# A change to a kernel

A Trainium2 kernel in raw Bass. Each change is traced through the code before it is run; then its result is given, and at the end why.

## The inputs

From the reference program:

~~~python
kernel_name = 'mk_flamingo_gated_d2_seqx_r4_a4b20e'
~~~

The reference program's inputs, by name, type and shape:

~~~text
x: float32 [16, 256, 256]
ctx_1024: float32 [16, 256, 256]
itok_BxSx2_0_63: int32 [16, 256, 2]
mask_Bx1xSxS2_ik1: int32 [16, 1, 256, 256]
g_xattn: float32 [2]
g_ffn: float32 [2]
L0_xattn_Wq: float32 [256, 256]
L0_xattn_bq: float32 [256]
L0_xattn_Wk: float32 [256, 256]
L0_xattn_bk: float32 [256]
L0_xattn_Wv: float32 [256, 256]
L0_xattn_bv: float32 [256]
L0_xattn_Wp: float32 [256, 256]
L0_xattn_bp: float32 [256]
L0_ffn_gate_w: float32 [8, 256]
L0_ffn_gate_bias: float32 [8]
L0_ffn_w1: float32 [8, 512, 256]
L0_ffn_w2: float32 [8, 256, 512]
L0_ffn_w3: float32 [8, 512, 256]
L0_ffn_sw1: float32 [512, 256]
L0_ffn_sw2: float32 [256, 512]
L0_ffn_sw3: float32 [512, 256]
L1_xattn_W_q: float32 [256, 1024]
L1_xattn_b_q: float32 [1024]
L1_xattn_W_k: float32 [256, 1024]
L1_xattn_b_k: float32 [1024]
L1_xattn_W_v: float32 [256, 1024]
L1_xattn_b_v: float32 [1024]
L1_xattn_W_o: float32 [1024, 256]
L1_xattn_b_o: float32 [256]
L1_ffn_clip_x: float32 [1]
L1_ffn_clip_down: float32 [1]
L1_ffn_w_gate: float32 [704, 256]
L1_ffn_w_up: float32 [704, 256]
L1_ffn_w_down: float32 [256, 704]
~~~

## The kernel

This version passes the check below. Parts that the changes do not touch are left out, as marked.

~~~python
import concourse.bass as bass
from concourse import mybir
from contextlib import ExitStack
import math
import numpy as np
F32 = mybir.dt.float32
F16 = mybir.dt.float16
BF16 = mybir.dt.bfloat16
I32 = mybir.dt.int32
U32 = mybir.dt.uint32
ACT = mybir.ActivationFunctionType
ALU = mybir.AluOpType
AX = mybir.AxisListType
B, S, D = 16, 256, 256
P = 128
TILES = B * S // P
KD = D // P
H = 16
EPS = 1e-5
ROUND = 1.5 * 2.0 ** 23
class Counter:
    def __init__(self, sem, per, start=1):
        self.sem, self.per, self.start = sem, per, start
    def wait(self, eng, b, k):
        eng.wait_ge(self.sem, b * self.per + k + self.start)
class Chain:
    def __init__(self, sem, per):
        self.sem, self.per = sem, per
    def begin(self, b):
        self.b, self.k = b, 0
    def link(self, eng, ins):
        self.k += 1
        ins.then_inc(self.sem, 1)
        eng.wait_ge(self.sem, self.b * self.per + self.k)
    def end(self):
        assert self.k == self.per, (self.k, self.per)
class Scope:
    taken = []
    def __init__(self, nc, ctx, tag):
        self.nc, self.ctx, self.tag = nc, ctx, tag
    def sb(self, name, shape, dt=F32):
        return self.ctx.enter_context(self.nc.sbuf_tensor(f"{self.tag}_{name}", shape, dt))
    def ps(self, name, shape, dt=F32):
        return self.ctx.enter_context(self.nc.psum_tensor(f"{self.tag}_{name}", shape, dt))
    def sem(self, name):
        sem = self.nc.alloc_semaphore(f"{self.tag}_{name}")
        Scope.taken.append(sem)
        return sem
    def counter(self, name, per, start=1):
        sig = Counter(self.sem(name), per, start)
        if start:
            self.nc.sync.sem_inc(sig.sem, start)
        return sig
    def chain(self, name, per):
        return Chain(self.sem(name), per)
def end_of_part(nc):
    nc.clear_and_free_semaphores(list(Scope.taken))
    Scope.taken.clear()
    nc.all_engine_barrier()
def three_products(nc, out, a_hi, a_lo, b_hi, b_lo, chunks):
    n = 0
    last = None
    for kt in range(chunks):
        for a, b in ((a_hi, b_hi), (a_hi, b_lo), (a_lo, b_hi)):
            last = nc.tensor.matmul(out, a(kt), b(kt), start=(n == 0), stop=(n == 3 * chunks - 1))
            n += 1
    return last
# ... lines 68 to 77 left out
    cs = s.sb("cs", [P, TILES, 2, 4])
# ... lines 79 to 116 left out
            def link(ins):
                ch.link(dve, ins)
# ... lines 119 to 151 left out
def tile_stats(nc, X, st, t):
    return nc.vector.bn_stats(st[:, bass.ds(t, 1), :].rearrange("p a s -> p (a s)"), X[:, bass.ds(t, 1), :].rearrange("p a d -> p (a d)"))
def layernorm_stats(nc, ctx, tag, X, st, mean, rstd, whole=False):
# ... lines 155 to 159 left out
    stats_done, steps, var_ready, root_ready = s.sem("stats_done"), s.sem("steps"), s.sem("var_ready"), s.sem("root_ready")
# ... lines 161 to 171 left out
            def link(ins):
                ch.link(dve, ins)
# ... lines 174 to 191 left out
def load_split(nc, ctx, tag, jobs, width, beside=None):
    s = Scope(nc, ctx, tag)
    NS = min(len(jobs), 4)
    stage = [s.sb(f"stage{i}", [P, width]) for i in range(NS)]
# ... lines 196 to 225 left out
        for plan in plans:
# ... lines 227 to 230 left out
    def run(steps_front, steps_back):
        for k in range(max(len(steps_front), len(steps_back))):
            if k < len(steps_front):
                steps_front[k]()
            if k < len(steps_back):
                steps_back[k]()
# ... lines 237 to 243 left out
def attention0(nc, ctx, X, mean, rstd, ctxT_d, w_d, bias_d, consts):
# ... lines 245 to 247 left out
    W = {n: (s.sb(f"w{n}h", [P, KD * D], F16), s.sb(f"w{n}l", [P, KD * D], F16)) for n in "qkvp"}
# ... lines 249 to 251 left out
    Wv = {n: tuple(t[:].rearrange("p (k n) -> p k n", k=KD) for t in W[n]) for n in "qkvp"}
    GW = 64
    MROW = 32
    PAIRS = H // 2
# ... lines 256 to 258 left out
    xh, xl = s.sb("xh", [P, KD, S], F16), s.sb("xl", [P, KD, S], F16)
# ... lines 260 to 276 left out
    pF = [s.ps(f"pF{i}", [P, 512]) for i in range(2)]
# ... lines 278 to 283 left out
    consts_in, cleared, keys_cleared = s.sem("consts_in"), s.sem("cleared"), s.sem("keys_cleared")
    ctx_in, ctx_hi, ctx_lo = s.counter("ctx_in", 16), s.counter("ctx_hi", 1), s.counter("ctx_lo", 1)
    xn_ready, x_hi, x_lo = s.counter("xn_ready", 1), s.counter("x_hi", 1), s.counter("x_lo", 1)
# ... lines 287 to 299 left out
    TURNS, AHEAD = 14, 7
    def front_order(steps, scores, last, ahead=[]):
# ... lines 302 to 306 left out
    with nc.Block() as block:
# ... lines 308 to 447 left out
            def front(b, par):
                def inputs():
                    f_full.wait(act, b, 1)
                    nc.scalar.activation(xh[:].rearrange("p k t -> p (k t)"), pF[0][:], ACT.Copy).then_inc(x_hi.sem, 1)
                def k_copies():
                    for q in range(4):
                        f_full.wait(act, b, 5 + q)
                        for h in range(2):
                            last = nc.scalar.activation(K32[par][h][64 * h:64 * h + 64, 2 * q:2 * q + 2, :].rearrange("p a t -> p (a t)"),
                                                        K_BANKS[q][64 * h:64 * h + 64, :], ACT.Copy)
                        last.then_inc(k32_ready.sem, 1)
                def q32_copies():
                    for q in range(4):
                        f_full.wait(act, b, 11 + q)
                        nc.scalar.activation(Q32[par][:, 2 * q:2 * q + 2, :].rearrange("p a t -> p (a t)"), Q32_BANKS[q],
                                             ACT.Copy).then_inc(q32_ready.sem, 1)
                return front_order([inputs, none, k_copies], None, q32_copies, ahead(b))
            def back(b, par):
                def exps(p2):
                    pv_full.wait(act, b, max(p2 // 2 - 1, 0))
                    for h in (2 * p2, 2 * p2 + 1):
                        t_full.wait(act, b, h + 1)
                        nc.scalar.activation(PT[h % 8][:], pT[h % 2][:], ACT.Exp, scale=float(dh) ** -0.5).then_inc(p_ready.sem, 1)
                def finish():
                    g_full.wait(act, b, 3)
                    nc.scalar.activation(oh[:].rearrange("p k t -> p (k t)"), pG[:], ACT.Copy).then_inc(o_hi.sem, 1)
                return back_order(exps, None, 0, [none, finish, none])
# ... lines 475 to 477 left out
        def _(dve):
# ... lines 479 to 495 left out
                def link(ins):
                    front_steps.link(dve, ins)
# ... lines 498 to 565 left out
            def back(b, par):
# ... lines 567 to 583 left out
                def residual():
# ... lines 585 to 590 left out
                    back_steps.end()
                return back_order(None, out, 0, [normalise, low, residual])
# ... lines 593 to 599 stand in the diff
    INNER = H * dh
    PAIRS = H // 2
# ... lines 602 to 621 stand in the diff
    bo = s.sb("bo", [P, D])
    ctxin = s.sb("ctxin", [P, KD, S])
    ch, cl = [s.sb(f"ch{i}", [P, KD, S], F16) for i in range(2)], [s.sb(f"cl{i}", [P, KD, S], F16) for i in range(2)]
    xn = s.sb("xn", [P, 2, D])
    xh, xl = s.sb("xh", [P, KD, S], F16), s.sb("xl", [P, KD, S], F16)
    maskin = s.sb("maskin", [P, 2, S], I32)
    maskq = [s.sb(f"maskq{i}", [P, 2, S], BF16) for i in range(2)]
    k32, q32 = [s.sb(f"k32{i}", [P, 2, S]) for i in range(2)], [s.sb(f"q32{i}", [P, 2, S]) for i in range(2)]
    QN, KN = [s.sb(f"QN{i}", [P, PAIRS, S], F16) for i in range(2)], [s.sb(f"KN{i}", [P, PAIRS, S], F16) for i in range(2)]
    VH, VL = [s.sb(f"VH{i}", [P, 2, INNER], F16) for i in range(2)], [s.sb(f"VL{i}", [P, 2, INNER], F16) for i in range(2)]
    NM, SM, RS = [s.sb(f"NM{i}", [P, 2]) for i in range(4)], [s.sb(f"SM{i}", [P, 2]) for i in range(4)], [s.sb(f"RS{i}", [P, 2]) for i in range(4)]
    P32 = [s.sb(f"P32{i}", [P, 2, S]) for i in range(4)]
# ... lines 634 to 649 stand in the diff
    v_hi, v_lo = s.counter("v_hi", 4), s.counter("v_lo", 4)
    s_full, s_max, e_ready, r_ready, n_ready = (s.counter(n, UNITS) for n in ("s_full", "s_max", "e_ready", "r_ready", "n_ready"))
    t_full, p_hi, p_lo = (s.counter(n, UNITS) for n in ("t_full", "p_hi", "p_lo"))
# ... lines 653 to 658 left out
    def plan(*parts):
        turns = {}
        for t, do in parts:
            turns.setdefault(t, []).append(do)
        return turns
    def run(turns, *plans):
        for t in range(turns):
            for p in plans:
                for do in p.get(t, []):
                    do()
    def later(p):
# ... lines 670 to 688 stand in the diff
            sp.dma_start(bqk[:, 0, :], bias_d["q"]).then_inc(consts_in, 16)
            sp.dma_start(bqk[:, 1, :], bias_d["k"]).then_inc(consts_in, 16)
            sp.dma_start(bvt[:], bias_d["v"]).then_inc(consts_in, 16)
            sp.dma_start(bo[:], bias_d["o"].partition_broadcast(P)).then_inc(consts_in, 16)
            src = ctxT_d.rearrange("(k p) t -> p k t", p=P)
            mq = mask_d.rearrange("(t p) k -> p t k", p=P)
            def stack(b, par):
                ctx_lo.wait(sp, b, 0)
                sp.dma_start(ctxin[:], src[:, :, bass.ts(b, S)]).then_inc(ctx_in.sem, 16)
# ... lines 698 to 707 left out
                for half in range(2):
                    qk_split.wait(sp, b, 4 + 2 * half + 2)
                    pr = slice(4 * half, 4 * half + 4)
                    for a in range(2):
                        r = slice(64 * a, 64 * a + 64)
                        sp.dma_start(QS[par][a][0:64, pr, :], QN[0][r, pr, :]).then_inc(stacked[half].sem, 16)
                        sp.dma_start(QS[par][a][64:P, pr, :], QN[1][r, pr, :]).then_inc(stacked[half].sem, 16)
            with sp.Fori(0, B // 2) as i:
                stack(i * 2, 0)
# ... lines 717 to 722 stand in the diff
                    nc.gpsimd.tensor_tensor(cl[par][:], ctxin[:], ch[par][:], ALU.subtract).then_inc(ctx_lo.sem, 1)
                def split(n):
                    q = n % 4
                    pr = slice(2 * q, 2 * q + 2)
                    dst, src, flat = ((KN, k32, k_flat), (QN, q32, q_flat))[n // 4]
# ... lines 728 to 730 left out
                    nc.gpsimd.tensor_copy(dst[0][:, pr, :], src[q % 2][:]).then_inc(qk_high.sem, 1)
                    qk_high.wait(pool, b, n + 1)
                    nc.gpsimd.tensor_tensor(dst[1][:, pr, :], src[q % 2][:], dst[0][:, pr, :], ALU.subtract).then_inc(qk_split.sem, 1)
                def make_mask():
# ... lines 735 to 737 left out
                    nc.gpsimd.tensor_scalar(maskq[par][:], maskin[:], 0.0, MASKED, ALU.is_equal, ALU.mult).then_inc(masks.sem, 1)
# ... lines 739 to 741 left out
            def back(b, par):
                def normalise(u):
                    r_ready.wait(pool, b, u + 1)
                    nc.gpsimd.nop(nofuse=True)
                    for a in range(2):
# ... lines 747 to 755 stand in the diff
                for v, w in ((bvh, 0), (bvh, 1), (bvl, 0)):
                    last = nc.tensor.matmul(pG[:, 0:D], v[:, p2:p2 + 1].broadcast_to([P, P]), Wv["o"][w][:, p2, :],
                                            start=(n == 0), stop=(n == 3 * PAIRS - 1))
                    n += 1
            last.then_inc(folds, 1)
# ... lines 761 to 775 stand in the diff
                def keys(q, a):
# ... lines 777 to 782 stand in the diff
                            k_flat.wait(pe, b, q - 1)
                    chunk(1 + q, Wv["k"], ch[par], cl[par], q, a)
# ... lines 785 to 791 left out
                def values(n, kt):
                    j, half = n // 2, n % 2
                    if kt == 0:
                        if n < 2:
                            q_flat.wait(pe, b, 3 + n)
                        else:
# ... lines 798 to 804 stand in the diff
                return plan((START, inputs), *[(KEYS[i], lambda i=i: keys(i // 2, i % 2)) for i in range(8)],
                            *[(QUERIES[i], lambda i=i: queries(i // 2, i % 2)) for i in range(8)],
                            *[(VALUES[i], lambda i=i: values(i // 2, i % 2)) for i in range(8)])
            def back(b, par):
# ... lines 809 to 842 left out
                def project(p2):
# ... lines 844 to 846 left out
                    for j in range(2):
                        ts = slice(j * P, (j + 1) * P)
# ... lines 849 to 851 left out
                    if p2 == PAIRS - 1:
                        last.then_inc(g_full.sem, 1)
                return plan(*[(u, lambda u=u: scores(u)) for u in range(UNITS)],
# ... lines 855 to 861 stand in the diff
            nc.scalar.activation(bvh[:], bvt[:], ACT.Copy).then_inc(folds, 1)
            nc.scalar.activation(bqk[:, 0, :], bqk[:, 0, :], ACT.Copy, scale=-float(dh) ** -0.5).then_inc(folds, 1)
            act.wait_ge(folds, 2)
            def front(b, par):
                def context_high():
                    ctx_in.wait(act, b, 16)
                    if not isinstance(b, int) or b > 1:
                        f_full.wait(act, b, -f_full.per)
# ... lines 870 to 882 stand in the diff
                    j, half = n // 2, n % 2
# ... lines 884 to 890 stand in the diff
                def exps(u):
                    s_max.wait(act, b, u + 1)
# ... lines 893 to 896 left out
                def high(u):
# ... lines 898 to 901 left out
                    nc.scalar.activation(PH[p2 % 2][:, :, :, j * P:(j + 1) * P].rearrange("p a k q -> p (a k) q"),
                                         pT[u % 2][:].rearrange("p a k q -> p (a k) q"), ACT.Copy).then_inc(p_hi.sem, 1)
                def out_high(p2):
                    pv_full.wait(act, b, p2 + 1)
                    nc.scalar.activation(oh[p2 % 2][:], pO[:], ACT.Copy, scale=1.0 / LIFT).then_inc(o_hi.sem, 1)
# ... lines 907 to 913 stand in the diff
            dve.wait_ge(folds, 2)
            nc.vector.tensor_tensor(bvl[:], bvt[:], bvh[:], ALU.subtract).then_inc(folded, 1)
# ... lines 916 to 921 stand in the diff
                        f_full.wait(dve, b, 1 - f_full.per)
# ... lines 923 to 946 stand in the diff
                def maxima(u):
                    s_full.wait(dve, b, u + 1)
                    if u == 0:
                        masks.wait(dve, b, 1)
                    t_full.wait(dve, b, u - 3) if u > 2 or not isinstance(b, int) or b else None
# ... lines 952 to 968 left out
                def finish():
                    g_full.wait(dve, b, 1)
                    nc.vector.tensor_tensor(proj[:], pG[:].rearrange("p (t d) -> p t d", t=2),
                                                                 bo[:].unsqueeze(1).broadcast_to([P, 2, D]), ALU.add).then_inc(g_out.sem, 1)
                    g_out.wait(dve, b, 1)
                    xb = X[:, bass.ds(2 * b, 2), :].rearrange("p t d -> p (t d)")
                    nc.vector.scalar_tensor_tensor(xb, proj[:].rearrange("p t d -> p (t d)"), gates[:, 1:2], xb, ALU.mult, ALU.add)\
                        .then_inc(x_done.sem, 1)
# ... lines 977 to 983 stand in the diff
SLOT_TILES = TOPK * TILES + NE
def moe_router(nc, ctx, X, mean, rstd, XT, gwh, gwl, rows_d, L, consts):
# ... lines 986 to 991 left out
    xt_full, xt_ready, l_full, l_out = s.counter("xt_full", 1), s.counter("xt_ready", 1), s.counter("l_full", 1), s.counter("l_out", 1)
# ... lines 993 to 1090 left out
    before, ones = s.sb("before", [P, P], BF16), s.sb("ones", [P, P], BF16)
# ... lines 1092 to 1134 left out
            def link(ins):
                ch.link(dve, ins)
# ... lines 1137 to 1197 left out
def slot_table(nc, ctx, slots_d, tok, POS, IDS, ident):
    s = Scope(nc, ctx, "st")
    NB = 4
    zero = s.sb("zero", [SLOT_TILES, P])
    back = s.sb("back", [SLOT_TILES, P])
    idx = [s.sb(f"idx{i}", [P, 1], U32) for i in range(NB)]
# ... lines 1204 to 1213 left out
    def on_pool(pool):
        nc.gpsimd.memset(zero[:], 0.0).then_inc(zero_ready, 1)
        pool.wait_ge(zeroed, 16)
        def scatter(i, first):
            for q in range(NB):
                k, half = q % TOPK, q // TOPK
# ... lines 1220 to 1238 left out
    def on_dve(dve):
        dve.wait_ge(ids_full, 1)
        nc.vector.tensor_copy(IDS[:], pI[:])
    return on_sync, on_pool, on_pe, on_dve
def steps_of(eng, n, step):
    step(0, 0, lambda d: d // 4, True, False)
    with eng.Fori(0, n // 4 - 1) as i:
        for u in range(1, 5):
# ... lines 1247 to 1253 stand in the diff
    hh, hl = s.sb("hh", [P, FK, P], F16), s.sb("hl", [P, FK, P], F16)
    pG, pU, pH = s.ps("pG", [P, F0]), s.ps("pU", [P, F0]), s.ps("pH", [P, FK * P])
# ... lines 1256 to 1260 left out
    if routed:
        IDS, ETAB, rows_d, y_d = routed
        idx = [s.sb(f"idx{i}", [P, 1], U32) for i in range(4)]
# ... lines 1264 to 1266 left out
        pX = s.ps("pX", [P, 2, KD, P], F16)
        idx_ready = s.counter("idx_ready", 1)
# ... lines 1269 to 1278 stand in the diff
                    nc.gpsimd.nop(nofuse=True)
                    nc.gpsimd.indirect_dma_start(out=xg[q][:].rearrange("p a d -> p (a d)"), out_offset=None, in_=rows_d,
                                                 in_offset=bass.IndirectOffsetOnAxis(ap=idx[q][:], axis=0))\
# ... lines 1282 to 1291 stand in the diff
                with sp.Fori(0, n // 4) as i:
                    for q in range(4):
                        st = i * 4 + q
                        y_out.wait(sp, st, 1)
                        sp.dma_start(yv[bass.ds(st, 1), :, :].rearrange("a p d -> (a p) d"), yb[q][:]).then_inc(stored[q].sem, 16)
# ... lines 1297 to 1306 left out
        def _(pe):
# ... lines 1308 to 1325 left out
            def step(st, q, turn, first, last_one):
                if routed:
# ... lines 1328 to 1332 left out
                    src = xt[q % 2]
# ... lines 1334 to 1354 left out
        def _(act):
            def step(st, q, turn, first, last_one):
                gate_full.wait(act, st, 1)
                h_ready.wait(act, st, 0)
# ... lines 1359 to 1365 stand in the diff
                xt_full.wait(dve, st, 1)
                nc.vector.tensor_copy(xt[q % 2][:], pX[:]).then_inc(xt_ready.sem, 1)
# ... lines 1368 to 1375 left out
            def step(st, q, turn, first, last_one):
                if routed:
                    if first:
                        xt_copy(0, 0)
                    if not last_one:
                        up_full.wait(dve, st, 0)
                        xt_copy(st + 1, q + 1)
                up_full.wait(dve, st, 1)
                silu_ready.wait(dve, st, 1)
                ht_full.wait(dve, st, 0)
                nc.vector.tensor_tensor(h[:], SG[:], pU[:], ALU.mult).then_inc(h_ready.sem, 1)
                if not first:
                    result(st - 1, (q - 1) % 4, turn(-1))
                hh_ready.wait(dve, st, 1)
                nc.vector.tensor_tensor(hl[:].rearrange("p k t -> p (k t)"), pH[:], hh[:].rearrange("p k t -> p (k t)"),
                                        ALU.subtract).then_inc(hl_ready.sem, 1)
                if last_one:
                    result(st, q, turn(0))
            steps_of(dve, n, step)
# ... lines 1395 to 1446 stand in the diff
    IDS = s.sb("IDS", [P, SLOT_TILES], U32)
    flat = "p k n -> p (k n)"
    with ExitStack() as c2:
        load_split(nc, c2, "wg", [(gw_d.rearrange("(k p) n -> p k n", p=P), gw[0][:].rearrange(flat), gw[1][:].rearrange(flat))], KD * NE)
    with ExitStack() as c2:
        jobs = [(w_d[n][e].rearrange("(k p) n -> p k n", p=P), W[n][0][:, e, :, :].rearrange(flat), W[n][1][:, e, :, :].rearrange(flat))
# ... lines 1453 to 1456 left out
    with ExitStack() as c2:
        moe_route(nc, c2, L, gb_d, consts[7], consts, tok, POS, GW, ETAB)
    with ExitStack() as c2:
# ... lines 1460 to 1466 stand in the diff
BLK = 512
QMAX = 127.0
# ... lines 1469 to 1577 left out
        col_ready, row_full, top_ready, all_full, st = (s.sem(f"{name}{x}") for x in ("col", "rowf", "topr", "allf", "st"))
# ... lines 1579 to 1583 left out
        def on_dve(dve, scale_done):
            ch = Chain(st, 0)
            ch.begin(0)
            dve.wait_ge(row_full, 1)
            nc.vector.reduce_max(top[:], pR[:], AX.X).then_inc(top_ready, 1)
            dve.wait_ge(all_full, 1)
            ch.link(dve, nc.vector.tensor_tensor(scale[:, which:which + 1], pB[:], sig[:, which:which + 1], ALU.mult))
            ch.link(dve, nc.vector.tensor_scalar(scale[:, which:which + 1], scale[:, which:which + 1], 1.0 / QMAX, None, ALU.mult))
            nc.vector.reciprocal(inv[:, which:which + 1], scale[:, which:which + 1]).then_inc(scale_done, 1)
# ... lines 1593 to 1601 left out
        q_ready, xt_full, xt_out = s2.counter("q_ready", 1), s2.counter("xt_full", 1), s2.counter("xt_out", 1)
        keep = s.ctx
        s.ctx = c2
        col_ready, scale_pe, scale_dve = scale_steps("a", 0, mcol[:])
        s.ctx = keep
# ... lines 1607 to 1685 left out
        scales, cleared = s2.sem("scales"), s2.sem("cleared")
# ... lines 1687 to 1741 left out
        hq_ready, y_full, scaled, added = s2.counter("hq_ready", 1), s2.counter("y_full", 2), s2.counter("scaled", 2), s2.counter("added", 2)
        stored = s2.sem("stored")
        keep = s.ctx
        s.ctx = c2
        col_ready, scale_pe, scale_dve = scale_steps("b", 1, hcol[:])
        s.ctx = keep
# ... lines 1748 to 1817 left out
def network(nc, out_d, scratch, x_d, ctxT_d, itok_d, mask_d, g_x_d, g_f_d, w0, b0, wm, gate_w_d, gate_b_d, w1, b1, wf, clip_d):
    with ExitStack() as ctx:
        s = Scope(nc, ctx, "g")
        X = s.sb("X", [P, TILES, D])
        consts = (s.sb("ident", [P, P]), s.sb("ident16", [P, P], F16), s.sb("identb", [P, P], BF16), s.sb("is0", [P, 1]),
                  s.sb("not0", [P, 1]), s.sb("cosT", [P, TILES, H]), s.sb("sinT", [P, TILES, H]), s.sb("gates", [P, 4]))
        POS, GW = s.sb("POS", [P, TOPK, TILES], U32), s.sb("GW", [P, TOPK, TILES])
        st, mean, rstd = s.sb("st", [P, TILES, 6]), s.sb("mean", [P, TILES]), s.sb("rstd", [P, TILES])
# ... lines 1826 to 1829 left out
        with ExitStack() as c2:
            attention0(nc, c2, X, mean, rstd, ctxT_d, w0, b0, consts)
        end_of_part(nc)
# ... lines 1833 to 1843 stand in the diff
            ffn1(nc, c2, X, mean, rstd, wf, clip_d, out_d, consts)
def kernel(**inputs):
# ... lines 1846 to 1849 left out
    def given(name, a):
        arrays[name] = np.ascontiguousarray(a)
        return nc.dram_tensor(name, arrays[name].shape, mybir.dt.from_np(arrays[name].dtype), kind="ExternalInput").ap()
# ... lines 1853 to 1861 left out
    wm = {}
    for n in ("w1", "w3", "w2"):
        routed = given(f"m{n}", v[f"L0_ffn_{n}"].transpose(0, 2, 1))
        shared = given(f"ms{n}", v[f"L0_ffn_s{n}"].T)
        wm[n] = [routed[e, :, :] for e in range(NE)] + [shared]
    gate_w, gate_b = given("gate_w", v["L0_ffn_gate_w"].T), given("gate_bias", v["L0_ffn_gate_bias"])
    w1 = {n: given(f"w1{n}", v[f"L1_xattn_W_{n}"]) for n in "qkvo"}
    b1 = {n: given(f"b1{n}", v[f"L1_xattn_b_{n}"].reshape(H // 2, P).T if n in "qkv" else v[f"L1_xattn_b_{n}"]) for n in "qkvo"}
    wf = {n[0]: given(f"wf{n}", v[f"L1_ffn_w_{n}"]) for n in ("gate", "up", "down")}
    clip = (given("clip_x", v["L1_ffn_clip_x"]), given("clip_down", v["L1_ffn_clip_down"]))
    scratch = (nc.dram_tensor("rows", [B * S, 2 * D], F16, kind="Internal").ap(),
               nc.dram_tensor("slots", [SLOT_TILES * P, 1], F32, kind="Internal").ap(),
               nc.dram_tensor("ys", [SLOT_TILES * P, D], F32, kind="Internal").ap())
# ... lines 1875 to 1878 left out
~~~

## The check

Each version is built for the chip and then run in the instruction-level simulator with its race detector on. The run must end, and the outputs must be finite and agree with the reference within bounds. A version can fail by a data race, a semaphore race, a deadlock, NaN or inf, wrong values, a read of memory that it has not written, or a refusal by the build. The simulator fills memory that was never written with NaN and refuses most reads of bytes that still belong to an earlier tile.

## Change 1, to the kernel above

~~~diff
--- before.py
+++ after.py
@@ -593,7 +593,7 @@
             normalised(0, True)
             pipeline(dve, front, back)
             x_done.wait(dve, B, 0)
-def attention1(nc, ctx, X, mean, rstd, ctxT_d, mask_d, w_d, bias_d, consts, combine):
+def attention1(nc, ctx, X, XW, ctxT_d, mask_d, bias_d, consts, POS, GW, y_d):
     ident, ident16, identb, is0, not0, cosT, sinT, gates = consts
     s = Scope(nc, ctx, "a1")
     dh = 64
@@ -602,20 +602,11 @@
     UNITS = 2 * PAIRS
     LIFT = 4096.0
     MASKED = 2.0 ** 40
-    W = {n: (s.sb(f"w{n}h", [P, KD * INNER], F16), s.sb(f"w{n}l", [P, KD * INNER], F16)) for n in "qkvo"}
     QS = [[s.sb(f"QS{i}{a}", [P, PAIRS, S], F16) for a in range(2)] for i in range(2)]
     KD2 = [[s.sb(f"KD{i}{a}", [P, PAIRS, S], F16) for a in range(2)] for i in range(2)]
     KZ = [[s.sb(f"KZ{i}{a}", [P, PAIRS, S], F16) for a in range(2)] for i in range(2)]
-    with ExitStack() as c2:
-        on_pool, add_share = moe_combine(nc, c2, X, *combine)
-        def on_dve(dve, n, jobs):
-            nc.vector.memset(KZ[n // 2][n % 2][64:P, :, :], 0.0)
-            add_share(dve, n, jobs)
-        beside = (on_pool, on_dve)
-        load_split(nc, c2, "w1", [(w_d[n].rearrange("(k p) n -> p k n", p=P), W[n][0][:], W[n][1][:]) for n in "qkvo"], KD * INNER, beside)
-    with ExitStack() as c2:
-        layernorm_stats(nc, c2, "l2", X, combine[0], mean, rstd)
-    Wv = {n: tuple(t[:].rearrange("p (k n) -> p k n", k=PAIRS if n == "o" else KD) for t in W[n]) for n in "qkvo"}
+    Wv = {n: tuple(XW[:, 2 * i + part, :].rearrange("p (k n) -> p k n", k=PAIRS if n == "o" else KD) for part in range(2))
+          for i, n in enumerate("qkvo")}
     bqk = s.sb("bqk", [P, 2, PAIRS])
     bvt = s.sb("bvt", [P, PAIRS])
     bvh, bvl = s.sb("bvh", [P, PAIRS], F16), s.sb("bvl", [P, PAIRS], F16)
@@ -634,16 +625,25 @@
     PH, PL = [s.sb(f"PH{i}", [P, 2, 2, S], F16) for i in range(2)], [s.sb(f"PL{i}", [P, 2, 2, S], F16) for i in range(2)]
     oh, ol = [s.sb(f"oh{i}", [P, S], F16) for i in range(2)], [s.sb(f"ol{i}", [P, S], F16) for i in range(2)]
     proj = s.sb("proj", [P, 2, D])
+    pick = [[s.sb(f"pick{i}{q}", [P, 1], U32) for q in range(2 * TOPK)] for i in range(2)]
+    routed = [[s.sb(f"routed{i}{q}", [P, D]) for q in range(2 * TOPK)] for i in range(2)]
+    bn = s.sb("bn", [P, 2, 6])
+    moments = [s.sb(f"moments{i}", [P, 2, 2]) for i in range(2)]
+    rstd = [s.sb(f"rstd{i}", [P, 2]) for i in range(2)]
+    half, var, root, corr = s.sb("half", [P, 2]), s.sb("var", [P, 2]), s.sb("root", [P, 2]), s.sb("corr", [P, 2])
     pF = [s.ps(f"pF{i}", [P, 512]) for i in range(2)]
     pS = [s.ps(f"pS{i}", [P, 2, S]) for i in range(2)]
     pT = [s.ps(f"pT{i}", [P, 2, 2, P]) for i in range(2)]
     pO = s.ps("pO", [P, S])
     pG = s.ps("pG", [P, 512])
-    consts_in, folded, folds = s.sem("consts_in"), s.sem("folded"), s.sem("folds")
+    consts_in, cleared, folded, folds = s.sem("consts_in"), s.sem("cleared"), s.sem("folded"), s.sem("folds")
     ctx_in, mask_in = s.counter("ctx_in", 16), s.counter("mask_in", 16)
     ctx_hi, ctx_lo, masks = s.counter("ctx_hi", 1), s.counter("ctx_lo", 1), s.counter("masks", 1)
     xn_ready, x_hi, x_lo = s.counter("xn_ready", 1), s.counter("x_hi", 1), s.counter("x_lo", 1)
     f_full = s.counter("f_full", 13)
+    pick_ready, gathered = s.counter("pick_ready", 4), [s.counter(f"gathered{i}", 64, start=0) for i in range(2)]
+    combined, var_ready, root_ready = s.counter("combined", 1), s.counter("var_ready", 1), s.counter("root_ready", 1)
+    comb_steps = s.chain("comb_steps", 7)
     k_flat, q_flat = s.counter("k_flat", 4), s.counter("q_flat", 4)
     qk_high, qk_split = s.counter("qk_high", 8), s.counter("qk_split", 8)
     stacked = [s.counter(f"stacked{half}", 160) for half in range(2)]
@@ -670,19 +670,25 @@
         return {t - UNITS: p[t] for t in p if t >= UNITS}
     def now(p):
         return {t: p[t] for t in p if t < UNITS}
-    def batches(eng, front, back):
-        def step(new, old, soon):
+    def batches(eng, comb, front, back):
+        def step(new, old, *soon):
             (new_low, new_first), (old_low, old_first) = new, old
             run(UNITS, later(old_low), now(new_low), now(new_first), later(old_first), *soon)
         idle = ({}, {})
-        run(UNITS, now(front(0, 0)))
-        step(back(0, 0), idle, (later(front(0, 0)), now(front(1, 1))))
-        with eng.Fori(0, B // 2 - 1) as i:
-            b = i * 2
-            step(back(b + 1, 1), back(b, 0), (later(front(b + 1, 1)), now(front(b + 2, 0))))
-            step(back(b + 2, 0), back(b + 1, 1), (later(front(b + 2, 0)), now(front(b + 3, 1))))
-        step(back(B - 1, 1), back(B - 2, 0), (later(front(B - 1, 1)),))
-        step(idle, back(B - 1, 1), ())
+        run(UNITS, comb(0, 0, 0))
+        run(UNITS, now(front(0, 0)), comb(1, 1, 0))
+        step(back(0, 0), idle, later(front(0, 0)), now(front(1, 1)), comb(2, 0, 1))
+        with eng.Fori(0, B // 2 - 2) as i:
+            b = i * 2 + 1
+            step(back(b, 1), back(b - 1, 0), later(front(b, 1)), now(front(b + 1, 0)), comb(b + 2, 1, i + 1))
+            step(back(b + 1, 0), back(b, 1), later(front(b + 1, 0)), now(front(b + 2, 1)), comb(b + 3, 0, i + 2))
+        step(back(B - 3, 1), back(B - 4, 0), later(front(B - 3, 1)), now(front(B - 2, 0)), comb(B - 1, 1, B // 2 - 1))
+        step(back(B - 2, 0), back(B - 3, 1), later(front(B - 2, 0)), now(front(B - 1, 1)))
+        step(back(B - 1, 1), back(B - 2, 0), later(front(B - 1, 1)))
+        step(idle, back(B - 1, 1))
+    def uncombined(b, par, turn):
+        return {}
+    GATHER, ADD, ROOT, REFINE = 8, 12, 13, 15
     with nc.Block() as block:
         @block.sync
         def _(sp):
@@ -717,6 +723,27 @@
                 stack(i * 2 + 1, 1)
         @block.gpsimd
         def _(pool):
+            nc.gpsimd.memset(half[:], -0.5).then_inc(cleared, 1)
+            pool.wait_ge(cleared, 1)
+            for z in (z for zs in KZ for z in zs):
+                nc.gpsimd.memset(z[64:P, :, :], 0.0).then_inc(cleared, 1)
+            pool.wait_ge(cleared, 5)
+            def comb(b, par, turn):
+                def gathers():
+                    if not isinstance(b, int) or b > 1:
+                        combined.wait(pool, b, -1)
+                    for q in range(2 * TOPK):
+                        nc.gpsimd.tensor_copy(pick[par][q][:], POS[:, q % TOPK, bass.ds(2 * b + q // TOPK, 1)]).then_inc(pick_ready.sem, 1)
+                    pick_ready.wait(pool, b, 4)
+                    nc.gpsimd.nop(nofuse=True)
+                    for q in range(2 * TOPK):
+                        nc.gpsimd.indirect_dma_start(out=routed[par][q][:], out_offset=None, in_=y_d,
+                                                     in_offset=bass.IndirectOffsetOnAxis(ap=pick[par][q][:], axis=0)).then_inc(gathered[par].sem, 16)
+                def inverse_root():
+                    var_ready.wait(pool, b, 1)
+                    nc.gpsimd.nop(nofuse=True)
+                    nc.gpsimd.tensor_tensor(root[:], var[:], half[:], ALU.pow).then_inc(root_ready.sem, 1)
+                return plan((GATHER, gathers), (ROOT, inverse_root))
             def front(b, par):
                 def context_low():
                     ctx_hi.wait(pool, b, 1)
@@ -747,9 +774,10 @@
                         last = nc.gpsimd.tensor_scalar(P32[u % 4][:, a, :], P32[u % 4][:, a, :], RS[u % 4][:, a:a + 1], LIFT, ALU.mult, ALU.mult)
                     last.then_inc(n_ready.sem, 1)
                 return plan(*[(u + LAG_R, lambda u=u: normalise(u)) for u in range(UNITS)]), {}
-            batches(pool, front, back)
+            batches(pool, comb, front, back)
         @block.tensor
         def _(pe):
+            pe.wait_ge(cleared, 5)
             pe.wait_ge(folded, 1)
             n = 0
             for p2 in range(PAIRS):
@@ -761,15 +789,16 @@
             def front(b, par):
                 def inputs():
                     xn_ready.wait(pe, b, 1)
-                    v_lo.wait(pe, b, 0)
+                    if not isinstance(b, int) or b:
+                        v_lo.wait(pe, b, -1)
                     for kt in range(KD):
                         for j in range(2):
-                            last = nc.tensor.transpose(pF[0][:, kt * S + j * P:kt * S + (j + 1) * P],
+                            last = nc.tensor.transpose(pF[par][:, kt * S + j * P:kt * S + (j + 1) * P],
                                                        xn[:, j, kt * P:(kt + 1) * P], ident[:])
                     last.then_inc(f_full.sem, 1)
                 def chunk(job, wt, ah, al, q, a):
                     m = slice((2 * q + a) * P, (2 * q + a + 1) * P)
-                    last = three_products(nc, pF[job % 2][:, a * S:(a + 1) * S], lambda kt: wt[0][:, kt, m], lambda kt: wt[1][:, kt, m],
+                    last = three_products(nc, pF[(job + par) % 2][:, a * S:(a + 1) * S], lambda kt: wt[0][:, kt, m], lambda kt: wt[1][:, kt, m],
                                           lambda kt: ah[:, kt, :], lambda kt: al[:, kt, :], KD)
                     if a == 1:
                         last.then_inc(f_full.sem, 1)
@@ -777,6 +806,7 @@
                     if a == 0:
                         if q == 0:
                             ctx_lo.wait(pe, b, 1)
+                            v_lo.wait(pe, b, 0)
                         elif q == 1:
                             x_lo.wait(pe, b, 1)
                         else:
@@ -798,7 +828,7 @@
                             v_lo.wait(pe, b, n - 1)
                     ts, cs = slice(j * P, (j + 1) * P), slice(half * 512, half * 512 + 512)
                     for i, (c, w) in enumerate(((ch, 0), (ch, 1), (cl, 0))):
-                        last = nc.tensor.matmul(pF[(9 + n) % 2][:], c[par][:, kt, ts], Wv["v"][w][:, kt, cs],
+                        last = nc.tensor.matmul(pF[(9 + n + par) % 2][:], c[par][:, kt, ts], Wv["v"][w][:, kt, cs],
                                                 start=(kt == 0 and i == 0), stop=(kt == 1 and i == 2))
                     if kt == 1:
                         last.then_inc(f_full.sem, 1)
@@ -855,7 +885,7 @@
                             *[(u + LAG_T, lambda u=u: transposes(u)) for u in range(UNITS)],
                             *[(2 * p2 + LAG_PV, lambda p2=p2: pv(p2)) for p2 in range(PAIRS)],
                             *[(2 * p2 + LAG_OUT, lambda p2=p2: project(p2)) for p2 in range(PAIRS)]), {}
-            batches(pe, front, back)
+            batches(pe, uncombined, front, back)
         @block.scalar
         def _(act):
             act.wait_ge(consts_in, 64)
@@ -870,13 +900,13 @@
                     nc.scalar.activation(ch[par][:], ctxin[:], ACT.Copy).then_inc(ctx_hi.sem, 1)
                 def inputs():
                     f_full.wait(act, b, 1)
-                    nc.scalar.activation(xh[:].rearrange("p k t -> p (k t)"), pF[0][:], ACT.Copy).then_inc(x_hi.sem, 1)
+                    nc.scalar.activation(xh[:].rearrange("p k t -> p (k t)"), pF[par][:], ACT.Copy).then_inc(x_hi.sem, 1)
                 def queries(q):
                     f_full.wait(act, b, 6 + q)
                     qk_split.wait(act, b, 3 + q if q > 1 else 0) if q > 1 or not isinstance(b, int) or b else None
                     for a in range(2):
                         p2 = 2 * q + a
-                        last = nc.scalar.activation(q32[q % 2][:, a, :], pF[(5 + q) % 2][:, a * S:(a + 1) * S], ACT.Identity,
+                        last = nc.scalar.activation(q32[q % 2][:, a, :], pF[(5 + q + par) % 2][:, a * S:(a + 1) * S], ACT.Identity,
                                                     bias=bqk[:, 0, p2:p2 + 1], scale=-float(dh) ** -0.5)
                     last.then_inc(q_flat.sem, 1)
                 def values(n):
@@ -884,7 +914,7 @@
                     f_full.wait(act, b, 10 + n)
                     if n == 0 and (not isinstance(b, int) or b > 1):
                         pv_full.wait(act, b, -PAIRS)
-                    nc.scalar.activation(VH[par][:, j, half * 512:half * 512 + 512], pF[(9 + n) % 2][:], ACT.Copy).then_inc(v_hi.sem, 1)
+                    nc.scalar.activation(VH[par][:, j, half * 512:half * 512 + 512], pF[(9 + n + par) % 2][:], ACT.Copy).then_inc(v_hi.sem, 1)
                 return plan((0, context_high), (START, inputs), *[(QUERIES[2 * q + 1], lambda q=q: queries(q)) for q in range(4)],
                             *[(VALUES[2 * q + 1], lambda q=q: values(q)) for q in range(4)])
             def back(b, par):
@@ -907,7 +937,7 @@
                 return (plan(*[(u + LAG_T, lambda u=u: high(u)) for u in range(UNITS)],
                              *[(2 * p2 + LAG_PV, lambda p2=p2: out_high(p2)) for p2 in range(PAIRS)]),
                         plan(*[(u, lambda u=u: exps(u)) for u in range(UNITS)]))
-            batches(act, front, back)
+            batches(act, uncombined, front, back)
         @block.vector
         def _(dve):
             dve.wait_ge(consts_in, 64)
@@ -916,6 +946,35 @@
             dve.wait_ge(folds, 3)
             nc.vector.tensor_tensor(bo[:], bo[:], pG[:, 0:D], ALU.add).then_inc(folded, 1)
             dve.wait_ge(folded, 2)
+            def comb(b, par, turn):
+                def link(ins):
+                    comb_steps.link(dve, ins)
+                def add():
+                    comb_steps.begin(b)
+                    gathered[par].wait(dve, turn, 64)
+                    for k in range(TOPK):
+                        for j in range(2):
+                            x = X[:, bass.ds(2 * b + j, 1), :].rearrange("p a d -> p (a d)")
+                            last = nc.vector.scalar_tensor_tensor(x, routed[par][TOPK * j + k][:], GW[:, k, bass.ds(2 * b + j, 1)], x, ALU.mult, ALU.add)
+                        link(last)
+                    nc.vector.nop(nofuse=True)
+                    for j in range(2):
+                        last = nc.vector.bn_stats(bn[:, j, :], X[:, bass.ds(2 * b + j, 1), :].rearrange("p a d -> p (a d)"))
+                    last.then_inc(combined.sem, 1)
+                    combined.wait(dve, b, 1)
+                    nc.vector.nop(nofuse=True)
+                    for j in range(2):
+                        last = nc.vector.bn_aggr(moments[par][:, j, :], bn[:, j, :])
+                    link(last)
+                    nc.vector.tensor_scalar(var[:], moments[par][:, :, 1], EPS, None, ALU.add).then_inc(var_ready.sem, 1)
+                def finish():
+                    root_ready.wait(dve, b, 1)
+                    link(nc.vector.tensor_tensor(corr[:], root[:], root[:], ALU.mult))
+                    link(nc.vector.tensor_tensor(corr[:], corr[:], var[:], ALU.mult))
+                    link(nc.vector.tensor_scalar(corr[:], corr[:], -0.5, 1.5, ALU.mult, ALU.add))
+                    link(nc.vector.tensor_tensor(rstd[par][:], root[:], corr[:], ALU.mult))
+                    comb_steps.end()
+                return plan((ADD, add), (REFINE, finish))
             def front(b, par):
                 def normalised():
                     if not isinstance(b, int) or b:
@@ -923,24 +982,24 @@
                     for j in range(2):
                         t = 2 * b + j
                         last = nc.vector.tensor_scalar(xn[:, j, :], X[:, bass.ds(t, 1), :].rearrange("p a d -> p (a d)"),
-                                                       mean[:, bass.ds(t, 1)], rstd[:, bass.ds(t, 1)], ALU.subtract, ALU.mult)
+                                                       moments[par][:, j, 0:1], rstd[par][:, j:j + 1], ALU.subtract, ALU.mult)
                     last.then_inc(xn_ready.sem, 1)
                 def inputs():
                     x_hi.wait(dve, b, 1)
-                    nc.vector.tensor_tensor(xl[:].rearrange("p k t -> p (k t)"), pF[0][:], xh[:].rearrange("p k t -> p (k t)"),
+                    nc.vector.tensor_tensor(xl[:].rearrange("p k t -> p (k t)"), pF[par][:], xh[:].rearrange("p k t -> p (k t)"),
                                             ALU.subtract).then_inc(x_lo.sem, 1)
                 def keys(q):
                     f_full.wait(dve, b, 2 + q)
                     qk_split.wait(dve, b, q - 1 if q > 1 else -4) if q > 1 or not isinstance(b, int) or b else None
                     for a in range(2):
                         p2 = 2 * q + a
-                        last = nc.vector.tensor_scalar(k32[q % 2][:, a, :], pF[(1 + q) % 2][:, a * S:(a + 1) * S], bqk[:, 1, p2:p2 + 1], None, ALU.add)
+                        last = nc.vector.tensor_scalar(k32[q % 2][:, a, :], pF[(1 + q + par) % 2][:, a * S:(a + 1) * S], bqk[:, 1, p2:p2 + 1], None, ALU.add)
                     last.then_inc(k_flat.sem, 1)
                 def values(n):
                     j, half = n // 2, n % 2
                     cs = slice(half * 512, half * 512 + 512)
                     v_hi.wait(dve, b, n + 1)
-                    nc.vector.tensor_tensor(VL[par][:, j, cs], pF[(9 + n) % 2][:], VH[par][:, j, cs], ALU.subtract).then_inc(v_lo.sem, 1)
+                    nc.vector.tensor_tensor(VL[par][:, j, cs], pF[(9 + n + par) % 2][:], VH[par][:, j, cs], ALU.subtract).then_inc(v_lo.sem, 1)
                 return plan((0, normalised), (START, inputs), *[(KEYS[2 * q + 1], lambda q=q: keys(q)) for q in range(4)],
                             *[(VALUES[2 * q + 1], lambda q=q: values(q)) for q in range(4)])
             def back(b, par):
@@ -977,7 +1036,7 @@
                 return {}, plan(*[(u, lambda u=u: maxima(u)) for u in range(UNITS)], *[(u + LAG_R, lambda u=u: inverse(u)) for u in range(UNITS)],
                             *[(u + LAG_T, lambda u=u: low(u)) for u in range(UNITS)],
                             *[(2 * p2 + LAG_PV, lambda p2=p2: out_low(p2)) for p2 in range(PAIRS)], (END, finish))
-            batches(dve, front, back)
+            batches(dve, comb, front, back)
             x_done.wait(dve, B, 0)
 NE, TOPK, F0 = 8, 2, 512
 FK = F0 // P
@@ -1247,7 +1306,7 @@
             step(i * 4 + u, u % 4, lambda d: i + (u + d) // 4, False, False)
     for st in range(n - 3, n):
         step(st, st % 4, lambda d: (st + d) // 4, False, st == n - 1)
-def mlp_phase(nc, ctx, tag, n, X, XT, W1, W3, W2, consts, routed, beside=None):
+def mlp_phase(nc, ctx, tag, n, X, XT, W1, W3, W2, consts, routed, beside=None, ahead=None):
     ident, ident16, gates = consts[0], consts[1], consts[7]
     s = Scope(nc, ctx, tag)
     SG, h = s.sb("SG", [P, F0]), s.sb("h", [P, F0])
@@ -1269,10 +1328,26 @@
         gathered = [s.counter(f"gathered{i}", 16, start=0) for i in range(4)]
         stored = [s.counter(f"stored{i}", 16) for i in range(4)]
         xt_full, xt_ready = s.counter("xt_full", 1), s.counter("xt_ready", 1)
+    if ahead:
+        XW, next_w_d = ahead
+        stage = [s.sb(f"stage{i}", [P, KD * F0]) for i in range(2)]
+        staged = [s.sem(f"staged{i}") for i in range(2)]
+        next_hi, next_lo = s.sem("next_hi"), s.sem("next_lo")
+        AHEAD = 8
+        SPANS = [(1 + 2 * j, min(3 + 2 * j, n // 4)) for j in range(AHEAD + 1)]
+        def columns(j, part):
+            return XW[:, 2 * (j // 2) + part, (j % 2) * KD * F0:(j % 2 + 1) * KD * F0]
+        def next_load(eng, j):
+            src = next_w_d["qkvo"[j // 2]].rearrange("(k p) n -> p k n", p=P)
+            k = src.shape[1] // 2
+            eng.dma_start(stage[j % 2][:].rearrange("p (k n) -> p k n", k=k), src[:, (j % 2) * k:(j % 2 + 1) * k, :]).then_inc(staged[j % 2], 16)
     with nc.Block() as block:
         if routed:
             @block.gpsimd
             def _(pool):
+                def next_low(j):
+                    pool.wait_ge(next_hi, j + 1)
+                    nc.gpsimd.tensor_tensor(columns(j, 1), stage[j % 2][:], columns(j, 0), ALU.subtract).then_inc(next_lo, 1)
                 def gather(st, q):
                     nc.gpsimd.tensor_copy(idx[q][:], IDS[:, bass.ds(st, 1)]).then_inc(idx_ready.sem, 1)
                     idx_ready.wait(pool, st, 1)
@@ -1282,10 +1357,13 @@
                         .then_inc(gathered[q].sem, 16)
                 for q in range(4):
                     gather(q, q)
-                with pool.Fori(1, n // 4) as i:
-                    for q in range(4):
-                        xt_full.wait(pool, i * 4, q - 3)
-                        gather(i * 4 + q, q)
+                for j, (i0, i1) in enumerate(SPANS):
+                    with pool.Fori(i0, i1) as i:
+                        for q in range(4):
+                            xt_full.wait(pool, i * 4, q - 3)
+                            gather(i * 4 + q, q)
+                    if j < AHEAD:
+                        next_low(j)
             @block.sync
             def _(sp):
                 yv = y_d.rearrange("(s p) d -> s p d", p=P)
@@ -1359,7 +1437,26 @@
                 nc.scalar.activation(SG[:], pG[:], ACT.Silu).then_inc(silu_ready.sem, 1)
                 ht_full.wait(act, st, 1)
                 nc.scalar.activation(hh[:].rearrange("p k t -> p (k t)"), pH[:], ACT.Copy).then_inc(hh_ready.sem, 1)
-            steps_of(act, n, step)
+            def next_high(j):
+                if j >= 1 and j + 1 < AHEAD:
+                    act.wait_ge(next_lo, j)
+                    next_load(nc.scalar, j + 1)
+                act.wait_ge(staged[j % 2], 16 * (j // 2 + 1))
+                nc.scalar.activation(columns(j, 0), stage[j % 2][:], ACT.Copy).then_inc(next_hi, 1)
+            if ahead:
+                next_load(nc.scalar, 0)
+                next_load(nc.scalar, 1)
+                step(0, 0, lambda d: d // 4, True, False)
+                for j, (i0, i1) in enumerate(SPANS):
+                    with act.Fori(i0 - 1, i1 - 1) as i:
+                        for u in range(1, 5):
+                            step(i * 4 + u, u % 4, lambda d: i + (u + d) // 4, False, False)
+                    if j < AHEAD:
+                        next_high(j)
+                for st in range(n - 3, n):
+                    step(st, st % 4, lambda d: (st + d) // 4, False, st == n - 1)
+            else:
+                steps_of(act, n, step)
         @block.vector
         def _(dve):
             def xt_copy(st, q):
@@ -1395,52 +1492,13 @@
             if beside:
                 beside[3](dve)
             y_out.wait(dve, n, 0)
-def moe_combine(nc, ctx, X, st, POS, GW, y_d):
-    s = Scope(nc, ctx, "mc")
-    NB = 8
-    ROUNDS = TILES * TOPK // NB
-    idx = [[s.sb(f"idx{u}{i}", [P, 1], U32) for i in range(NB)] for u in range(2)]
-    y = [[s.sb(f"y{u}{i}", [P, D]) for i in range(NB)] for u in range(2)]
-    idx_ready = s.sem("idx_ready")
-    gathered = [[s.counter(f"gathered{u}{i}", 16, start=0) for i in range(NB)] for u in range(2)]
-    added = s.counter("added", NB)
-    def on_pool(pool):
-        def gathers(i, u, first):
-            if not first:
-                added.wait(pool, i, -NB)
-            for q in range(NB):
-                nc.gpsimd.tensor_copy(idx[u][q][:], POS[:, q % TOPK, bass.ds(i * (NB // TOPK) + q // TOPK, 1)]).then_inc(idx_ready, 1)
-            pool.wait_ge(idx_ready, (i + 1) * NB)
-            nc.gpsimd.nop(nofuse=True)
-            for q in range(NB):
-                nc.gpsimd.indirect_dma_start(out=y[u][q][:], out_offset=None, in_=y_d,
-                                             in_offset=bass.IndirectOffsetOnAxis(ap=idx[u][q][:], axis=0)).then_inc(gathered[u][q].sem, 16)
-        gathers(0, 0, True)
-        gathers(1, 1, True)
-        with pool.Fori(1, ROUNDS // 2) as j:
-            for u in range(2):
-                gathers(j * 2 + u, u, False)
-    def on_dve(dve, part, parts):
-        with dve.Fori(ROUNDS // 2 * part // parts, ROUNDS // 2 * (part + 1) // parts) as j:
-            for u in range(2):
-                i = j * 2 + u
-                for q in range(NB):
-                    t = i * (NB // TOPK) + q // TOPK
-                    x = X[:, bass.ds(t, 1), :].rearrange("p a d -> p (a d)")
-                    gathered[u][q].wait(dve, j, 16)
-                    added.wait(dve, i, q)
-                    nc.vector.scalar_tensor_tensor(x, y[u][q][:], GW[:, q % TOPK, bass.ds(t, 1)], x, ALU.mult, ALU.add).then_inc(added.sem, 1)
-                    if q % TOPK == TOPK - 1:
-                        added.wait(dve, i, q + 1)
-                        tile_stats(nc, X, st, t)
-    return on_pool, on_dve
-def moe(nc, ctx, X, mean, rstd, w_d, gw_d, gb_d, consts, scratch, POS, GW):
+def moe(nc, ctx, X, XW, mean, rstd, w_d, gw_d, gb_d, next_w_d, consts, scratch, POS, GW):
     rows_d, slots_d, y_d = scratch
     s = Scope(nc, ctx, "mo")
     W = {n: tuple(s.sb(f"{n}{part}", [P, NE + 1, FK if n == "w2" else KD, D if n == "w2" else F0], F16) for part in "hl")
          for n in ("w1", "w3", "w2")}
     gw = [s.sb(f"gw{part}", [P, KD, NE], F16) for part in "hl"]
-    XT = s.sb("XT", [P, 2, KD, TILES * P], F16)
+    XT = XW[:].rearrange("p (s k h) n -> p s k (h n)", s=2, k=KD)
     L = s.sb("L", [P, TILES, NE])
     tok = s.sb("tok", [P, TILES])
     ETAB = s.sb("ETAB", [1, SLOT_TILES], I32)
@@ -1460,7 +1518,7 @@
         table = slot_table(nc, c2, slots_d, tok, POS, IDS, consts[0])
         mlp_phase(nc, c2, "ms", TILES, X, XT, W["w1"], W["w3"], W["w2"], consts, None, table)
     with ExitStack() as c2:
-        mlp_phase(nc, c2, "me", SLOT_TILES, X, XT, W["w1"], W["w3"], W["w2"], consts, (IDS, ETAB, rows_d, y_d))
+        mlp_phase(nc, c2, "me", SLOT_TILES, X, XT, W["w1"], W["w3"], W["w2"], consts, (IDS, ETAB, rows_d, y_d), None, (XW, next_w_d))
 I1 = 704
 IT = -(-I1 // P)
 LASTROWS = I1 - (IT - 1) * P
@@ -1833,11 +1891,13 @@
         with ExitStack() as c2:
             layernorm_stats(nc, c2, "l1", X, st, mean, rstd, whole=True)
         with ExitStack() as c2:
-            moe(nc, c2, X, mean, rstd, wm, gate_w_d, gate_b_d, consts, scratch, POS, GW)
-        end_of_part(nc)
-        with ExitStack() as c2:
-            attention1(nc, c2, X, mean, rstd, ctxT_d, mask_d, w1, b1, consts, (st, POS, GW, scratch[2]))
-        end_of_part(nc)
+            XW = Scope(nc, c2, "xw").sb("XW", [P, 8, TILES * P // 2], F16)
+            with ExitStack() as c3:
+                moe(nc, c3, X, XW, mean, rstd, wm, gate_w_d, gate_b_d, w1, consts, scratch, POS, GW)
+            end_of_part(nc)
+            with ExitStack() as c3:
+                attention1(nc, c3, X, XW, ctxT_d, mask_d, b1, consts, POS, GW, scratch[2])
+            end_of_part(nc)
         with ExitStack() as c2:
             layernorm_stats(nc, c2, "l3", X, st, mean, rstd, whole=True)
         with ExitStack() as c2:
~~~

### Trace

1. Diff in order.
 - `attention1`: new signature. `W`, its load, the `KZ` memset beside it, `moe_combine` and the `l2` statistics go; `Wv` views `XW`.
 - New tiles `pick`, `routed`, `bn`, `moments`, `rstd`, `half`, `var`, `root`, `corr`; new semaphores `cleared`, `pick_ready`, `gathered`, `combined`, `var_ready`, `root_ready`, `comb_steps`.
 - `batches` is respaced with a `comb` stage. Pool: memsets, gathers, pow. PE, ACT, DVE: `pF` index shifted by `par`. DVE: `comb`, per-batch `moments`/`rstd`.
 - `mlp_phase`: `ahead`, `SPANS`, staged load of the next weights by ACT and Pool.
 - `moe`: `XT` becomes a view of `XW`. `network`: `XW` spans both parts.

2. Shape of `XW`. It is `[P, 8, 32*128//2 = 2048]` F16, 32768 bytes, the same as the old `XT`. `"p (s k h) n -> p s k (h n)"` with s=k=2 gives h=2, so the last axis is 4096 and contiguous. For weights, row `2*i+part` holds 2048 = KD*1024. `columns(j, part)` picks row `2*(j//2)+part`, 1024 columns at `(j%2)*1024`. For q, `src` is [P,2,1024] and half is one k; for o it is [P,8,256] and half is four k. Both fill 1024 columns in the order `Wv` reads.

3. Is `XT` still read while `XW` is overwritten? The overwrite runs in the routed phase, where PE has `src = xt[q % 2]`; the shared phase `ms` that consumes `XT` is an earlier Block. Lines 1328 to 1332 are not shown, but the quoted source is `xt`.

4. Staging protocol. Loads 0 and 1 are issued first. At j=1, `act.wait_ge(next_lo, 1)` precedes load 2 into `stage[0]`: low(0) is done, and low(0) waited for `next_hi` 1, so both readers finished. At j=6, `next_lo` 6 precedes load 7 into `stage[1]`, last used by j=5. `staged[j%2]` waits 16, 32, 48, 64, with one DMA in flight per semaphore, as the Trainium skill's DMA page asks.

5. Loop split. n=72, n//4=18. Pool spans are (1,3),(3,5)...(15,17),(17,18), covering 1 to 17 once. ACT spans are (0,2)...(16,17), covering 0 to 16, then steps 69 to 71. Coverage is equal to `steps_of`.

6. Can ACT and Pool block each other? Before `next_low(j)` Pool has gathered through tile 11+8j, needing `xt_full` through 7+8j. ACT reaches `next_high(j)` after step 8+8j, with lookahead 9+8j at most: already gathered. Of Pool's work, `next_high(j)` waits for at most low(j-1), which lies behind gathers through 3+8j. Each wait points backwards; no cycle.

7. `KZ`. `cleared` gets 1 for `half` and 4 for the `KZ` tensors, total 5; Pool and PE both wait 5. The removed memset covered `[64:P]` of the same four. PE's wait is ahead of every score matmul, so the zeros are ordered.

8. Comb schedule. UNITS=16, all comb turns are at most 15. Calls: comb(0), comb(1), comb(2,0,1); loop i=0..5 gives b=1,3..11 with comb(2i+3,1,i+1) and comb(2i+4,0,i+2), ending comb(14,0,7); then comb(15,1,7). Back and front run 0..15 once each with parity matching. Comb(b) always falls in the step before now(front(b)), where `normalised` sits at turn 0.

9. Gather buffers. For b>1, `combined.wait(pool, b, -1)` is sem >= b; start 1 plus b-1 batches is exactly comb(b-2) done adding. So `routed[par]` and `pick[par]` are free. `pick_ready` at 4b+5 precedes the DMAs. `gathered[par].wait(dve, turn, 64)` needs all four DMAs of this turn, and the next four are issued only after `combined`. Index `TOPK*j+k` matches q = 2j+k.

10. Chain count: two links in the k loop, one after `bn_aggr`, four in `finish`: seven, as declared. X in-place adds: k=1 follows a wait on the k=0 pair's last op. `bn_stats` is behind the second link; `bn_aggr` is behind `combined`. `moments` and `rstd` are link-waited before `normalised` takes them as scalars, so the VectorE page's stale-scalar hazard is covered.

11. `var`: Pool reads it after `var_ready`, DVE after `root_ready`, which implies both the write and Pool's read. The next write follows `finish` in DVE order. `root` is next written after `var_ready` of b+1, behind the linked reads. The Newton lines give root*(1.5 - 0.5*root²*var), correct.

12. `pF` parity. Batch b job 0 uses bank `par`; batch b-1 job 11 used that bank and job 12 the other. `v_lo.wait(pe, b, -1)` is >= 4b, i.e. three of the previous four values read by DVE, and DVE read after ACT (`v_hi`). Key job 1 enters the other bank behind `v_lo.wait(pe, b, 0)`, all four. Job 2 returns to bank `par` behind `x_lo`. Every reader carries the same `+ par`. No bank is written while read.

13. Turn order and deadlock: GATHER 8, ADD 12, ROOT 13, REFINE 15, each waiting on an earlier turn of the other engine; comb runs last in its turn. Nothing needed by DVE at turn 12 lies behind Pool's turn 13.

14. Name `half`: the `stacked` comprehension and the inner functions have their own scope; no printed line rebinds it in the Pool body.

15. Space in `me`, visible bytes: X 32768, constants 5144, tables and stats 1536, `XW` 32768, six weight tiles 110592, `gw`/`L`/`tok`/`ETAB`/`IDS` 1792, `SG`,`h`,`hh`,`hl` 6144. Taking `yb` as 4096, `xg` 4096, `xt` 2048 from their uses, plus `idx` 16: 201000. New `stage` 8192: 209192 against about 208 KiB usable. Lines 1256 to 1260 and 1264 to 1266 are hidden, so the sum is not final, but the visible part fits. `attention1` trades an equal 32768 for `XW` and adds about 8.4 KB to roughly 198 KB, also below the limit.

16. Operands: Pool `pow` on two SBUF F32 tiles, `bn_aggr` on [P,6] to [P,2]; no PSUM for Pool. The Trainium skill does not say whether Pool takes `pow`; no printed rule forbids it.

17. Weighing: no ordering fault was found. The riskiest new access is job 0's write into `pF[par]`, closed by `v_lo.wait(pe, b, -1)`. Remaining doubt is SBUF room in `me` and acceptance of `pow`. The forecast is that it should pass.

Verdict before the run: it passes the check (chance of passing: 80 in 100).

### Result

The version passed the check. It also gave the right result on a Trainium2 chip.

## Why change 1 passed

A near version failed with a data race:

~~~text
RaceCondition: Serialization hazard (Pool instruction with Q7 core 0 writing SBUF partitions 64-79 then Pool instruction with Q7 core 4 writing SBUF partitions 64-79): the earlier instruction is Pool instruction #413 and engine Pool is only synchronized with Pool instructions through #409 when the current instruction issues; two Q7 cores both reading, or both writing, the same 16 SBUF partitions at the same time can corrupt data and hang the Pool engine (seen on trn2 hardware). Make the Pool engine wait for the earlier instruction's completion before it issues the current one.
Earlier instruction:
[cut]
~~~

From that version to this one:

~~~diff
--- before.py
+++ after.py
@@ -724,7 +724,8 @@
         @block.gpsimd
         def _(pool):
+            nc.gpsimd.memset(half[:], -0.5).then_inc(cleared, 1)
+            pool.wait_ge(cleared, 1)
             for z in (z for zs in KZ for z in zs):
                 nc.gpsimd.memset(z[64:P, :, :], 0.0).then_inc(cleared, 1)
-            nc.gpsimd.memset(half[:], -0.5).then_inc(cleared, 1)
             pool.wait_ge(cleared, 5)
             def comb(b, par, turn):
~~~

The easiest place to break is the start of the Pool body, where the change puts five memsets in a row with different start partitions. `nc.gpsimd.memset(z[64:P, :, :], 0.0)` starts at partition 64, so core 0 writes partitions 64-79. `half` is `[P, 2]`, so `nc.gpsimd.memset(half[:], -0.5)` starts at 0 and core 4 writes 64-79.

The rule comes from the message: two Q7 cores writing the same 16 partitions must be separated by a completion wait. The GPSIMD page adds that consecutive Pool instructions are no barrier between cores. Disjoint tensors do not help.

In the near version the `half` memset followed the four `KZ` memsets with no wait. The message's pair, core 0 then core 4 on 64-79, is that order. Instruction #413 is likely the last `KZ` memset, since Pool was synchronized only through #409.

Here `half` goes first and `pool.wait_ge(cleared, 1)` closes it before core 0 writes at 64. The four `KZ` memsets share one start, so each core keeps its own partitions. `pool.wait_ge(cleared, 5)` closes them before later Pool work that starts at 0.

The trace in hindsight. The forecast was right, but the deciding risk was not examined. Step 7 counted "`cleared` gets 1 for `half` and 4 for the `KZ` tensors, total 5" and checked the zeros against PE. It never asked which Q7 core writes 64-79 in each memset, nor what `pool.wait_ge(cleared, 1)` is for; the near version also reaches 5, so that count cannot separate the two. Step 17 put the greatest risk in `pF[par]`.

Recounted: 72 tiles, 17 Pool trips, `4b+5` for `pick_ready`, 209192 bytes in `me`, of which the 10240 for `yb`, `xg` and `xt` are inferred from their uses.

Step 3 leans on left-out lines, step 15 on hidden tiles of `me`. Its "roughly 198 KB" for `attention1` is given without a sum, but the printed tiles, `XW` included and the new ones left out, add up to 198392 bytes. The result settles the space and `pow` doubts.

To carry over. When a change places Pool instructions with different start partitions next to each other, map each one's Q7 cores from its own start. Require a completion wait or an explicit drain wherever two cores write the same 16 partitions, even in unrelated tensors.
